# A change to a kernel

A Trainium2 kernel in raw Bass. Each change is traced through the code before it is run; then its result is given, and at the end why.

## The inputs

From the reference program:

~~~python
kernel_name = 'mk_flamingo_gated_d2_seqx_r8_8a2b3d'
~~~

The reference program's inputs, by name, type and shape:

~~~text
x: float32 [16, 64, 256]
ctx_1024: float32 [16, 64, 128]
mask_BxS2_bf1: bool [16, 64]
g_xattn: float32 [2]
g_ffn: float32 [2]
L0_xattn_Wq: float32 [256, 256]
L0_xattn_bq: float32 [256]
L0_xattn_Wk: float32 [128, 256]
L0_xattn_bk: float32 [256]
L0_xattn_Wv: float32 [128, 256]
L0_xattn_bv: float32 [256]
L0_xattn_Wkv_dca: float32 [128, 512]
L0_xattn_bkv_dca: float32 [512]
L0_xattn_qn_w: float32 [16]
L0_xattn_qn_b: float32 [16]
L0_xattn_kn_w: float32 [16]
L0_xattn_kn_b: float32 [16]
L0_xattn_kn_dca_w: float32 [16]
L0_xattn_kn_dca_b: float32 [16]
L0_xattn_Wo: float32 [256, 256]
L0_xattn_bo: float32 [256]
L0_ffn_gate_w: float32 [16, 256]
L0_ffn_Wg: float32 [16, 256, 64]
L0_ffn_Wu: float32 [16, 256, 64]
L0_ffn_Wd: float32 [16, 64, 256]
L0_ffn_sWg: float32 [256, 64]
L0_ffn_sWu: float32 [256, 64]
L0_ffn_sWd: float32 [64, 256]
L0_ffn_shared_gate_w: float32 [256, 1]
L1_xattn_Wq: float32 [256, 2048]
L1_xattn_Wk: float32 [128, 1024]
L1_xattn_Wv: float32 [128, 1024]
L1_xattn_Wo: float32 [2048, 256]
L1_ffn_lut: float32 [16]
L1_ffn_gate_idx: int32 [688, 256]
L1_ffn_up_idx: int32 [688, 256]
L1_ffn_down_idx: int32 [256, 688]
~~~

## The kernel

This version passes the check below. Parts that the changes do not touch are left out, as marked.

~~~python
from contextlib import ExitStack
import numpy as np
import concourse.bass as bass
from concourse import mybir
ALU = mybir.AluOpType
ACT = mybir.ActivationFunctionType
F32 = mybir.dt.float32
F32R = mybir.dt.float32r
BF16 = mybir.dt.bfloat16
I32 = mybir.dt.int32
U32 = mybir.dt.uint32
U8 = mybir.dt.uint8
AX = mybir.AxisListType.X
P = 128
B, S, D = 16, 64, 256
DV = 128
GROUPS = 4
TG = B * S // GROUPS
BG = TG // S
TILES = TG // P
DC = D // P
# ... lines 22 to 26 left out
E, F, TOPK = 16, 64, 4
EC = E * F // P
NL = E + 2
# ... lines 30 to 44 left out
GB = 2 * DC * 4 * F + 2 * D
NWS = DC * 2 * F + D + DC * NL
GCW = HG * D + HG // 2 * 2 * DV + HG * D
NCONST = P + 2 + E
NSEL = (EC + 1) * P
# ... lines 50 to 52 left out
    def up(self):
        self.n += 1
        return self.sem, 1
    def at(self, g, n):
        return self.sem, g * self.per_group + n
    def last(self, g):
        return self.at(g, self.n)
def build(nc, a):
    ctx = ExitStack()
    with ctx:
# ... lines 63 to 66 left out
        def signals(phase, **per_group):
            return {k: Signal(sem(f"{phase}_{k}"), n) for k, n in per_group.items()}
        ps = ctx.enter_context(nc.psum_tensor("ps", [P, 8, 512], F32))[:]
        x = sb("x", [P, GROUPS * TILES, D])
        ctx_T = sb("ctx_T", [P, B * S])
        ctx_n = sb("ctx_n", [P, TILES, DV])
        const = sb("const", [P, NCONST])
        ident, parity = const[:, 0:P], const[:, P:P + 2]
        iota = const[:, P + 2:P + 2 + E]
# ... lines 76 to 81 left out
        mask_rows = sb("mask_rows", [1, 2, TG], BF16)
# ... lines 83 to 90 left out
        xT_hi = sb("xT_hi", [P, DC, TG], F32R)
        xT_lo = sb("xT_lo", [P, DC, TG], F32R)
# ... lines 93 to 98 left out
        with nc.sbuf_tensor("workA", [P, 13248], F32) as early, \
                nc.sbuf_tensor("workAr", [P, 4 * TG + 2 * DC * TG], F32R) as early_r:
# ... lines 101 to 106 left out
        workr = sb("workr", [P, 8 * TG + NSEL], F32R)
# ... lines 108 to 126 left out
        def wB(w):
            v, n = w.rearrange("p (g n) -> p g n", g=GROUPS), DC * 4 * F
# ... lines 129 to 131 left out
        eg_hi, eu_hi, ed_hi = wB(wB_hi)
        eg_lo, eu_lo, ed_lo = wB(wB_lo)
        def wS(w):
            n = DC * 2 * F
            return (w[:, 0:n].rearrange("p (c n) -> p c n", c=DC), w[0:F, n:n + D],
                    w[:, n + D:].rearrange("p (c n) -> p c n", c=DC))
        sgu_hi, sd_hi, wr_hi = wS(wS_hi)
        sgu_lo, sd_lo, wr_lo = wS(wS_lo)
        def wF(w):
            n = DC * FC * P
            return (w[:, 0:n].rearrange("p (c n) -> p c n", c=DC), w[:, n:2 * n].rearrange("p (c n) -> p c n", c=DC),
                    w[:, 2 * n:2 * n + FC * D].rearrange("p (c n) -> p c n", c=FC))
        fg_hi, fu_hi, fd_hi = wF(wB_hi)
        fg_lo, fu_lo, fd_lo = wF(wB_lo)
        waited = sem("waited")
        const_in, gates_in, x_in, ctxT_in, vec_in, lut_in, mask_in = (
            sem(n) for n in ("const_in", "gates_in", "x_in", "ctxT_in", "vec_in", "lut_in", "mask_in"))
        wA_in, wS_in, sel_in, setup_pool, setup_act, setup_dve, out_done = (
            sem(n) for n in ("wA_in", "wS_in", "sel_in", "setup_pool", "setup_act", "setup_dve", "out_done"))
        front = signals("front", stat=4, var_ready=1, rstd_ready=1, xn_ready=2, xT_done=1, hi_ready=1, lo_ready=1)
        A = signals("A", dve=6, act=1, pool=2, ctx_hi=2, ctx_lo=2, kv_done=2, q_done=1, kv_ready=6, q_ready=1,
                    centred=1, squared=1, grp_var=1, grp_guess=1, scaled=1, qk_ready=2, qT_done=2, kT_ready=PAIRS0,
                    qx_ready=2, scores_done=2, maxed=4, shifted=4, exp_ready=2, summed=4, recip_ready=2,
                    probs_ready=4, pT_done=2, pT_ready=2, pv_done=1, an_ready=4, anT_done=1, an_hi=1, an_lo=1,
                    o_done=1, o_biased=1, x_done=1, prep_hi=1, prep_lo=1)
        A_prep_in = sem("A_prep_in")
        CH = EC + 1
        Bp = signals("B", dve=12, logits_done=1, shifted=1, exp_ready=1, gate_ready=1, comb_ready=2,
                     combT_done=1, combT_hi=1, combT_lo=1, gu_done=CH, tanh_ready=CH, h1=CH, h2=CH, bc_done=CH,
                     h3=CH, h_hi=CH, h_lo=CH, out_done=1, x_done=TILES, join_done=4, join_hi=4, join_lo=4)
        B_prep_in = sem("B_prep_in")
        C = signals("C", mask_ready=2, ctx_masked=TILES, cx_hi=1, cx_lo=1, q_done=2 * PAIRS1, q_ready=2 * PAIRS1,
                    scores_done=4, maxed=4, shifted=4, exp_ready=4, summed=4, recip_ready=4, probs_ready=4,
                    pT_done=4, pT_hi=4, pT_lo=4, z_done=2 * BG, z_hi=2 * BG, z_lo=2 * BG, out_done=2, x_done=2,
                    bits=4 * 3, level1=8 * 3, chosen=3 * 3, dec_hi=3, dec_lo=3)
# ... lines 167 to 173 stand in the diff
                dve.wait_ge(*front["stat"].at(f, t + 1))
                dve.sem_inc(waited, 1)
# ... lines 176 to 185 stand in the diff
        def turn(src, to):
            for c in range(DC):
                for t in range(TILES):
                    last = nc.tensor.transpose(ps[:, to, c * TG + t * P:c * TG + (t + 1) * P],
                                               src[:, t, c * P:(c + 1) * P], ident)
            return last
        def front_pe(pe, f, to):
            pe.wait_ge(*front["xn_ready"].at(f, TILES))
            turn(xn, to).then_inc(*front["xT_done"].up())
        def front_upper(act, f, to):
            act.wait_ge(*front["xT_done"].at(f, 1))
            nc.scalar.copy(split_tokens(xT_hi), ps[:, to, :]).then_inc(*front["hi_ready"].up())
        def front_lower(dve, f, to):
            dve.wait_ge(*front["hi_ready"].at(f, 1))
            nc.vector.tensor_tensor(split_tokens(xT_lo), ps[:, to, :], split_tokens(xT_hi).bitcast(F32),
                                    ALU.subtract).then_inc(*front["lo_ready"].up())
        def x_split(pe, f):
            pe.wait_ge(*front["hi_ready"].at(f, 1))
            pe.wait_ge(*front["lo_ready"].at(f, 1))
        def after(g):
            return (g + 1) % GROUPS
        def mm3(out, l_hi, l_lo, r_hi, r_lo, start, stop, loose=False):
            for i, (l, r) in enumerate(((l_hi, r_hi), (l_hi, r_lo), (l_lo, r_hi))):
                last = nc.tensor.matmul(out, l, r, start=start and i == 0, stop=stop and i == 2)
            return last
        take = carver(workA)
        qk = take(TILES * 2 * D)
        qk4 = qk.rearrange("p (t k n) -> p t k n", t=TILES, k=2)
        heads = qk.rearrange("p (h n) -> p h n", n=HD0)
        sq = take(TILES * 2 * D)
        probs = take(TILES * 1024).rearrange("p (t k n) -> p t k n", t=TILES, n=S)
        pT = take(TILES * 1024).rearrange("p (t k n) -> p t k n", t=TILES, n=P)
        vz = take(TILES * 8 * 2 * 32).rearrange("p (t k b n) -> p t k b n", t=TILES, k=8, b=2)
        vec, veck = take(NVEC), take(NVK)
        bq, bo, qn_w, qn_b = vec[:, 0:D], vec[:, D:2 * D], vec[:, 2 * D:2 * D + HD0], vec[:, 2 * D + HD0:]
        bkv, kn_w, kn_b = veck[:, 0:2 * D], veck[:, 2 * D:2 * D + HD0], veck[:, 2 * D + HD0:]
        vnext = take(TILES * D).rearrange("p (t n) -> p t n", t=TILES)
        kx = take(DC * BG * PAIRS0 * S).rearrange("p (k a n) -> p k a n", a=PAIRS0, n=S)
        qx = take(2 * DC * TG).rearrange("p (k h n) -> p k h n", h=2, n=S)
        an = take(TILES * D).rearrange("p (t n) -> p t n", t=TILES)
        gsum, gmean, gssq, gvar, gln, guess, gsq, gfix, grs = (take(64) for _ in range(9))
        mxA, smA, rcA = (take(64).rearrange("p (t n) -> p t n", t=TILES) for _ in range(3))
        take_r = carver(workAr)
        ctxm = [take_r(TG).rearrange("p (b n) -> p b n", b=BG) for _ in range(4)]
        aT_hi, aT_lo = (take_r(DC * TG).rearrange("p (c n) -> p c n", c=DC) for _ in range(2))
        def ctx_rows(g, lo, hi):
            return ctx_T[:, bass.ds(g * TG, TG)].rearrange("p (b n) -> p b n", b=BG)[:, :, lo:hi]
        def pe_A_kv(pe, n):
            pe.wait_ge(*A["ctx_hi"].at(n, 2))
            pe.wait_ge(*A["ctx_lo"].at(n, 2))
            for t in range(TILES):
                m = [c.rearrange("p b n -> p (b n)")[:, t * P:(t + 1) * P] for c in ctxm]
                mm3(ps[:, 4 + t, :], m[0], m[1], wkv_hi, wkv_lo, True, False)
                mm3(ps[:, 4 + t, :], m[2], m[3], wkvd_hi, wkvd_lo, False, True).then_inc(*A["kv_done"].up())
        def pe_A_q(pe, n):
            x_split(pe, n)
            pe.wait_ge(*A["kv_ready"].at(n, 2))
            for t in range(TILES):
                for c in range(DC):
                    last = mm3(ps[:, 4, t * D:(t + 1) * D], xT_hi[:, c, t * P:(t + 1) * P],
                               xT_lo[:, c, t * P:(t + 1) * P], wq_hi[:, c, :], wq_lo[:, c, :], c == 0, c == DC - 1)
            last.then_inc(*A["q_done"].up())
        def pe_A_turn(pe, n):
            pe.wait_ge(*A["qk_ready"].at(n, 2))
            for k in range(2):
                for c in range(DC):
                    for t in range(TILES):
                        last = nc.tensor.transpose(ps[:, 4 + k, c * TG + t * P:c * TG + (t + 1) * P],
                                                   qk4[:, t, k, c * P:(c + 1) * P], ident)
                last.then_inc(*A["qT_done"].up())
        def act_A_ctx(act, n):
            for i, (lo, hi) in enumerate(PARTS):
                nc.scalar.copy(ctxm[2 * i][:, :, lo:hi], ctx_rows(n, lo, hi)).then_inc(*A["ctx_hi"].up())
# ... lines 259 to 266 left out
        def act_A_qk(act, n):
# ... lines 268 to 272 left out
            for p in range(PAIRS0):
                r = slice(32 * p, 32 * p + 32)
                nc.scalar.copy(kx[r, :, p, :], ps[r, 5, :].rearrange("p (k n) -> p k n", n=S)
                               ).then_inc(*A["kT_ready"].up())
        def dve_A_ctx(dve, n):
            for i, (lo, hi) in enumerate(PARTS):
                dve.wait_ge(*A["ctx_hi"].at(n, i + 1))
                nc.vector.tensor_tensor(ctxm[2 * i + 1][:, :, lo:hi], ctx_rows(n, lo, hi),
                                        ctxm[2 * i][:, :, lo:hi].bitcast(F32), ALU.subtract
                                        ).then_inc(*A["ctx_lo"].up())
        def dve_A_kv(dve, n):
            for t in range(TILES):
                dve.wait_ge(*A["kv_done"].at(n, t + 1))
                nc.vector.tensor_tensor(qk4[:, t, 1, :], ps[:, 4 + t, 0:D], bkv[:, 0:D],
                                        ALU.add).then_inc(*A["kv_ready"].up())
                nc.vector.tensor_tensor(vnext[:, t, :], ps[:, 4 + t, D:2 * D], bkv[:, D:2 * D],
                                        ALU.add).then_inc(*A["kv_ready"].up())
        def dve_A_q(dve, n):
            dve.wait_ge(*A["q_done"].at(n, 1))
            nc.vector.tensor_tensor(qk4[:, :, 0, :], ps[:, 4, :].rearrange("p (t n) -> p t n", t=TILES),
                                    bc_mid(bq, TILES), ALU.add).then_inc(*A["q_ready"].up())
        def dve_A_mean(dve, n):
            dve.wait_ge(*A["kv_ready"].at(n, 4))
            dve.wait_ge(*A["q_ready"].at(n, 1))
            nc.vector.tensor_reduce(gsum, heads, AX, ALU.add).then_inc(*A["dve"].up())
            dve.wait_ge(*A["dve"].at(n, 1))
            nc.vector.tensor_scalar(gmean, gsum, 1.0 / HD0, None, ALU.mult).then_inc(*A["dve"].up())
            dve.wait_ge(*A["dve"].at(n, 2))
            nc.vector.tensor_tensor(heads, heads, bc_last(gmean, HD0), ALU.subtract).then_inc(*A["centred"].up())
        def dve_A_var(dve, n):
            dve.wait_ge(*A["squared"].at(n, 1))
            nc.vector.tensor_reduce(gssq, sq.rearrange("p (h n) -> p h n", n=HD0), AX, ALU.add
                                    ).then_inc(*A["dve"].up())
            dve.wait_ge(*A["dve"].at(n, 3))
            nc.vector.tensor_scalar(gvar, gssq, 1.0 / HD0, 1e-6, ALU.mult, ALU.add).then_inc(*A["grp_var"].up())
        def dve_A_scale(dve, n):
            dve.wait_ge(*A["grp_guess"].at(n, 1))
            nc.vector.tensor_tensor(gsq, guess, guess, ALU.mult).then_inc(*A["dve"].up())
            dve.wait_ge(*A["dve"].at(n, 4))
            nc.vector.scalar_tensor_tensor(out=gfix, in0=gsq, scalar=-0.5, in1=gvar, op0=ALU.mult,
                                           op1=ALU.mult).then_inc(*A["dve"].up())
            dve.wait_ge(*A["dve"].at(n, 5))
            nc.vector.scalar_tensor_tensor(out=grs, in0=gfix, scalar=1.5, in1=guess, op0=ALU.add,
                                           op1=ALU.mult).then_inc(*A["dve"].up())
            dve.wait_ge(*A["dve"].at(n, 6))
            nc.vector.tensor_tensor(heads, heads, bc_last(grs, HD0), ALU.mult).then_inc(*A["scaled"].up())
# ... lines 319 to 324 left out
        def pool_A_affine(pool, n):
            pool.wait_ge(*A["scaled"].at(n, 1))
            for i, ws in enumerate(((qn_w, kn_w), (qn_b, kn_b))):
                for k, w in enumerate(ws):
                    v = qk4[:, :, k, :].rearrange("p t (h n) -> p t h n", n=HD0)
                    wb = w.unsqueeze(1).unsqueeze(1).broadcast_to([P, TILES, H0, HD0])
                    if i == 0:
                        nc.gpsimd.tensor_tensor(v, v, wb, ALU.mult).then_inc(*A["pool"].up())
                    else:
                        pool.wait_ge(*A["pool"].at(n, k + 1))
                        nc.gpsimd.tensor_tensor(v, v, wb, ALU.add).then_inc(*A["qk_ready"].up())
# ... lines 336 to 346 left out
        def pe_A_probs(pe, g, t):
            pe.wait_ge(*A["probs_ready"].at(g, 2 * t + 2))
            for k in range(8):
                last = nc.tensor.transpose(ps[:, 2 * t + k // 4, k % 4 * P:(k % 4 + 1) * P],
                                           probs[:, t, 2 * k:2 * k + 2, :].rearrange("p a b -> p (a b)"), ident)
# ... lines 352 to 364 left out
        def pe_A_out(pe, g):
            pe.wait_ge(*A["an_hi"].at(g, 1))
            pe.wait_ge(*A["an_lo"].at(g, 1))
            for t in range(TILES):
                for c in range(DC):
                    last = mm3(ps[:, 1, t * D:(t + 1) * D], aT_hi[:, c, t * P:(t + 1) * P],
# ... lines 371 to 376 left out
        def act_A_probs(act, g, t):
            act.wait_ge(*A["pT_done"].at(g, t + 1))
            nc.scalar.copy(split_tokens(pT[:, t]), split_tokens(ps[:, 2 * t:2 * t + 2, :])
                           ).then_inc(*A["pT_ready"].up())
        def act_A_an(act, g):
            act.wait_ge(*A["pv_done"].at(g, 1))
            for b in range(2):
                for h in range(2):
                    src = ps[S * h:S * h + S, 6:8, :].rearrange("p t (k b h n) -> p (t k) b h n", b=2, h=2, n=HD0)
                    dst = an[S * b:S * b + S].rearrange("p t (k h n) -> p (t k) h n", k=8, h=2)
                    nc.scalar.copy(dst[:, :, h, :], src[:, :, b, h, :]).then_inc(*A["an_ready"].up())
        def act_A_upper(act, g):
            act.wait_ge(*A["anT_done"].at(g, 1))
            nc.scalar.copy(split_tokens(aT_hi), ps[:, 0, :]).then_inc(*A["an_hi"].up())
        def act_A_prep(act, g):
            act.wait_ge(A_prep_in, g * 16 + 16)
            nc.scalar.copy(wB_hi[:, bass.ds(g * GB, GB)], stage[:, 0:GB]).then_inc(*A["prep_hi"].up())
        def dve_A_shift(dve, g, t):
            dve.wait_ge(*A["scores_done"].at(g, t + 1))
            s = split_tokens(ps[:, 2 * t:2 * t + 2, :]).rearrange("p (k n) -> p k n", n=S)
            for i, (lo, hi) in enumerate(PARTS):
                nc.vector.tensor_reduce(mxA[:, t, 16 * i:16 * i + 16], s[:, :, lo:hi], AX,
                                        ALU.max).then_inc(*A["maxed"].up())
            for i, (lo, hi) in enumerate(PARTS):
                dve.wait_ge(*A["maxed"].at(g, 2 * t + i + 1))
                nc.vector.tensor_tensor(probs[:, t, :, lo:hi], s[:, :, lo:hi],
                                        bc_last(mxA[:, t, 16 * i:16 * i + 16], hi - lo),
                                        ALU.subtract).then_inc(*A["shifted"].up())
        def dve_A_sum(dve, g, t):
            dve.wait_ge(*A["exp_ready"].at(g, t + 1))
            for i, (lo, hi) in enumerate(PARTS):
                nc.vector.tensor_reduce(smA[:, t, 16 * i:16 * i + 16], probs[:, t, :, lo:hi], AX,
                                        ALU.add).then_inc(*A["summed"].up())
# ... lines 410 to 415 left out
        def dve_A_add(dve, g):
            dve.wait_ge(*A["o_done"].at(g, 1))
            nc.vector.tensor_tensor(an, ps[:, 1, :].rearrange("p (t n) -> p t n", t=TILES), bc_mid(bo, TILES),
                                    ALU.add).then_inc(*A["o_biased"].up())
# ... lines 420 to 422 left out
            nc.vector.scalar_tensor_tensor(out=xg, in0=an, scalar=tg[:, 0:1], in1=xg, op0=ALU.mult,
                                           op1=ALU.add).then_inc(*A["x_done"].up())
        def pool_A_scale(pool, g, t):
            pool.wait_ge(*A["recip_ready"].at(g, t + 1))
            for i, (lo, hi) in enumerate(PARTS):
                v = probs[:, t, :, lo:hi]
                nc.gpsimd.tensor_tensor(v, v, bc_last(rcA[:, t, 16 * i:16 * i + 16], hi - lo),
                                        ALU.mult).then_inc(*A["probs_ready"].up())
# ... lines 431 to 488 left out
        def dve_A_start(dve):
            front_dve(dve, 0, 0)
# ... lines 491 to 498 left out
        def dve_A(dve, g, more):
            n = g + 1
            if more:
                front_dve(dve, n, n)
# ... lines 503 to 520 left out
            else:
                dve.wait_ge(*A["x_done"].at(g, 1))
                front_dve(dve, n, 0)
                front_lower(dve, n, 7)
            dve.wait_ge(*A["x_done"].at(g, 1))
        def pool_A_start(pool):
            front_pool(pool, 0)
            pool_A_affine(pool, 0)
        def pool_A(pool, g, more):
            n = g + 1
            if more:
                front_pool(pool, n)
            pool_A_scale(pool, g, 0)
            pool_A_scale(pool, g, 1)
            if more:
                pool_A_affine(pool, n)
            pool_A_prep(pool, g)
            if not more:
                front_pool(pool, n)
            pool.wait_ge(*A["x_done"].at(g, 1))
        def sp_A(sp, g):
            sp.dma_start(stage[:, 0:GB], a["wB"][bass.ds(g, 1)].rearrange("o p n -> p (o n)")).then_inc(A_prep_in, 16)
            sp.wait_ge(A_prep_in, g * 16 + 16)
            sp.sem_inc(waited, 1)
            sp.wait_ge(*A["x_done"].at(g, 1))
            sp.sem_inc(waited, 1)
        take = carver(work)
        lgs = take(TILES * NL).rearrange("p (t n) -> p t n", t=TILES)
        m8, ixf = (take(TILES * 8).rearrange("p (t n) -> p t n", t=TILES) for _ in range(2))
        ix = take(TILES * 8).bitcast(U32).rearrange("p (t n) -> p t n", t=TILES)
        ex, chosen, wsel = (take(TILES * E).rearrange("p (t n) -> p t n", t=TILES) for _ in range(3))
# ... lines 552 to 563 stand in the diff
        wo1 = stage[:, HG * D + HG * DV:GCW].rearrange("p (h n) -> p h n", h=HG)
# ... lines 565 to 597 stand in the diff
                pe.wait_ge(*Bp["h_hi"].at(g, k + 1))
                pe.wait_ge(*Bp["h_lo"].at(g, k + 1))
# ... lines 600 to 698 stand in the diff
            for t in range(TILES):
                nc.vector.max(m8[:, t, :], lgs[:, t, 0:E]).then_inc(*Bp["dve"].up())
            dve.wait_ge(*Bp["dve"].last(g))
            nc.vector.tensor_tensor(ex, lgs[:, :, 0:E], m8[:, :, 0:1].broadcast_to([P, TILES, E]),
                                    ALU.subtract).then_inc(*Bp["shifted"].up())
            for t in range(TILES):
                nc.vector.max_index(ix[:, t, :], m8[:, t, :], lgs[:, t, 0:E]).then_inc(*Bp["dve"].up())
            dve.wait_ge(*Bp["dve"].last(g))
            nc.vector.tensor_copy(ixf, ix).then_inc(*Bp["dve"].up())
            dve.wait_ge(*Bp["dve"].last(g))
            nc.vector.tensor_tensor(eq, iota.unsqueeze(1).unsqueeze(3).broadcast_to([P, TILES, E, TOPK]),
                                    ixf[:, :, 0:TOPK].unsqueeze(2).broadcast_to([P, TILES, E, TOPK]),
                                    ALU.is_equal).then_inc(*Bp["dve"].up())
            dve.wait_ge(*Bp["dve"].last(g))
            nc.vector.tensor_reduce(chosen, eq, AX, ALU.add).then_inc(*Bp["dve"].up())
            dve.wait_ge(*Bp["dve"].last(g))
            dve.wait_ge(*Bp["exp_ready"].at(g, 1))
            nc.vector.tensor_tensor(wsel, ex, chosen, ALU.mult).then_inc(*Bp["dve"].up())
            dve.wait_ge(*Bp["dve"].last(g))
            nc.vector.tensor_reduce(wsum, wsel, AX, ALU.add).then_inc(*Bp["dve"].up())
            dve.wait_ge(*Bp["dve"].last(g))
            nc.vector.reciprocal(wrec, wsum).then_inc(*Bp["dve"].up())
            dve.wait_ge(*Bp["dve"].last(g))
            nc.vector.tensor_scalar(whalf, wrec, 0.5, None, ALU.mult).then_inc(*Bp["dve"].up())
            dve.wait_ge(*Bp["dve"].last(g))
            nc.vector.tensor_tensor(comb[:, :, 0:E], wsel, bc_last(whalf, E), ALU.mult).then_inc(*Bp["comb_ready"].up())
            dve.wait_ge(*Bp["gate_ready"].at(g, 1))
            nc.vector.tensor_scalar(comb[:, :, E], sgate, 0.25, 0.25, ALU.mult, ALU.add).then_inc(*Bp["comb_ready"].up())
            gated(0)
# ... lines 728 to 742 stand in the diff
                xt = x[:, g * TILES + t, :]
                nc.vector.scalar_tensor_tensor(out=xt, in0=ps[:, 6 + t, 0:D], scalar=tg[:, 1:2], in1=xt,
                                               op0=ALU.mult, op1=ALU.add).then_inc(*Bp["x_done"].up())
            dve.wait_ge(*Bp["x_done"].at(g, TILES))
        def pool_B(pool, g):
            front_pool(pool, 5 + g)
# ... lines 749 to 755 stand in the diff
            sp.dma_start(stage, a["wC"][bass.ds(g, 1)].rearrange("o p n -> p (o n)")).then_inc(B_prep_in, 16)
            sp.wait_ge(B_prep_in, g * 16 + 16)
            sp.sem_inc(waited, 1)
            sp.wait_ge(*Bp["x_done"].at(g, TILES))
            sp.sem_inc(waited, 1)
        take = carver(work)
        qt = take(PAIRS1 * 2 * TG).rearrange("p (j b h n) -> p j b h n", j=PAIRS1, b=BG, h=2)
        pC = take(2 * 512).rearrange("p (s k n) -> p s k n", s=2, k=8)
        mxC, smC, rcC = (take(4 * 8).rearrange("p (s n) -> p s n", s=4) for _ in range(3))
        bits = take(4 * RMAX).bitcast(I32).rearrange("p (b n) -> p b n", b=4)
        lev = take(8 * RMAX).rearrange("p (j n) -> p j n", j=8)
        take_r = carver(workr)
        pT_hi, pT_lo = (take_r(TILES * 512).rearrange("p (t n) -> p t n", t=TILES) for _ in range(2))
        cx_hi, cx_lo = (take_r(TILES * DV).rearrange("p (t n) -> p t n", t=TILES) for _ in range(2))
        z_hi, z_lo = (shared_r[:, i * HALF * TG:(i + 1) * HALF * TG].rearrange("p (h n) -> p h n", h=HALF)
                      for i in range(2))
        idx = stage[:, 0:sum(ROUNDS)].bitcast(I32)
        ctx_g = stage[:, sum(ROUNDS):sum(ROUNDS) + TG]
        def decoded(w, g, r):
            if r < 2:
                return w[r][:, :, bass.ds(g * IG, IG)]
            return w[2][:, :, bass.ds(g * DG, DG)]
        def shape_r(v, r):
            return v.rearrange("p (c n) -> p c n", c=DC if r < 2 else FC)
        def pe_C(pe, g):
            x_split(pe, 8 + g)
            def queries(u):
                for j in range(PAIRS1):
# ... lines 784 to 786 left out
                    for h in range(2):
                        hh = 2 * n + h
                        for c in range(DC):
                            last = mm3(ps[:, 1 + n % 2, h * TG:(h + 1) * TG], wM_hi[:, hh, c * DV:(c + 1) * DV],
                                       wM_lo[:, hh, c * DV:(c + 1) * DV], xT_hi[:, c, :], xT_lo[:, c, :],
# ... lines 792 to 808 left out
            def mix(u):
                for s in range(2):
# ... lines 811 to 814 left out
                    for k in range(4):
                        last = nc.tensor.transpose(ps[:, 5, k * P:(k + 1) * P],
                                                   pC[:, s, 2 * k:2 * k + 2, :].rearrange("p a b -> p (a b)"), ident)
# ... lines 818 to 820 left out
                for t in range(TILES):
                    for b in range(2):
# ... lines 823 to 826 left out
                        mm3(ps[:, 6 + b, :], cx_hi[r, t, :], cx_lo[r, t, :], pT_hi[r, t, :], pT_lo[r, t, :],
                            True, True).then_inc(*C["z_done"].up())
            def output(u):
# ... lines 830 to 832 left out
                for t in range(TILES):
                    for h in range(HALF):
                        hh = u * HALF + h
                        last = mm3(ps[:, 0, t * D:(t + 1) * D], z_hi[:, h, t * P:(t + 1) * P],
# ... lines 837 to 849 left out
        def act_C(act, g):
            def queries(u):
                for j in range(PAIRS1):
# ... lines 853 to 856 left out
                    nc.scalar.copy(qt[:, j].rearrange("p b h n -> p h b n"),
# ... lines 858 to 864 left out
            def upper_probs(u):
                for s in range(2):
                    act.wait_ge(*C["pT_done"].at(g, 2 * u + s + 1))
                    dst = pT_hi.rearrange("p t (j n) -> p t j n", j=PAIRS1)[:, :, 2 * s:2 * s + 2, :]
                    nc.scalar.copy(dst.rearrange("p t j n -> p j t n"),
                                   ps[:, 5, :].rearrange("p (j t n) -> p j t n", j=2, t=2)).then_inc(*C["pT_hi"].up())
            def upper_z(u):
                for k in range(BG):
# ... lines 873 to 875 left out
                    nc.scalar.copy(z_hi[:, :, k * S:(k + 1) * S],
# ... lines 877 to 879 left out
            nc.scalar.copy(split_tokens(cx_hi), split_tokens(ctx_n)).then_inc(*C["cx_hi"].up())
# ... lines 881 to 885 left out
            for r in range(3):
                act.wait_ge(*C["chosen"].at(g, 3 * r + 3))
                nc.scalar.copy(decoded((fg_hi, fu_hi, fd_hi), g, r), shape_r(lev[:, 0, 0:ROUNDS[r]], r)
# ... lines 889 to 893 left out
        def dve_C(dve, g):
            front_dve(dve, 9 + g, after(g))
            nc.vector.tensor_scalar(mask_rows, mask_row8[:, bass.ds(g * TG, TG)].unsqueeze(1)
                                    .broadcast_to([1, 2, TG]), -1.0, MASKED, ALU.add, ALU.mult
                                    ).then_inc(*C["mask_ready"].up())
            nc.vector.tensor_copy(ctx_g, ctx_T[:, bass.ds(g * TG, TG)]).then_inc(*C["mask_ready"].up())
            dve.wait_ge(C_nat_in, g * 16 + 16)
            for t in range(TILES):
                nc.vector.tensor_scalar(ctx_n[:, t, :], ctx_n[:, t, :], mask_n[:, bass.ds(g * TILES + t, 1)], None,
                                        ALU.mult).then_inc(*C["ctx_masked"].up())
# ... lines 904 to 914 left out
            def sums(u):
                for s in range(2):
                    n = 2 * u + s
                    dve.wait_ge(*C["exp_ready"].at(g, n + 1))
                    nc.vector.tensor_reduce(smC[:, n, :], pC[:, s], AX, ALU.add).then_inc(*C["summed"].up())
                    dve.wait_ge(*C["summed"].at(g, n + 1))
                    nc.vector.reciprocal(rcC[:, n, :], smC[:, n, :]).then_inc(*C["recip_ready"].up())
            def lower_probs(u):
                for s in range(2):
                    dve.wait_ge(*C["pT_hi"].at(g, 2 * u + s + 1))
                    lo, hi = (v.rearrange("p t (j n) -> p t j n", j=PAIRS1)[:, :, 2 * s:2 * s + 2, :]
                              .rearrange("p t j n -> p j t n") for v in (pT_lo, pT_hi))
                    nc.vector.tensor_tensor(lo, ps[:, 5, :].rearrange("p (j t n) -> p j t n", j=2, t=2),
# ... lines 928 to 935 left out
            def add(u):
# ... lines 937 to 940 left out
                nc.vector.scalar_tensor_tensor(out=xg, in0=ps[:, 0, :].rearrange("p (t n) -> p t n", t=TILES),
                                               scalar=tg[:, 2:3], in1=xg, op0=ALU.mult,
                                               op1=ALU.add).then_inc(*C["x_done"].up())
            def decode(r):
# ... lines 945 to 954 left out
                for i, step in enumerate((1, 2, 4)):
# ... lines 956 to 976 left out
            add(0)
# ... lines 978 to 980 left out
            add(1)
            dve.wait_ge(*C["x_done"].at(g, 2))
        def pool_C(pool, g):
            front_pool(pool, 9 + g)
            def scale(u):
                for s in range(2):
                    n = 2 * u + s
                    pool.wait_ge(*C["recip_ready"].at(g, n + 1))
                    nc.gpsimd.tensor_tensor(pC[:, s], pC[:, s], bc_last(rcC[:, n, :], S),
                                            ALU.mult).then_inc(*C["probs_ready"].up())
            def level1(r):
# ... lines 992 to 996 left out
                for j in range(8):
                    nc.gpsimd.tensor_scalar(lev[:, j, 0:n], bits[:, 0, 0:n], lut_step[:, j:j + 1],
                                            lut[:, 2 * j:2 * j + 1], ALU.mult, ALU.add).then_inc(*C["level1"].up())
# ... lines 1000 to 1022 left out
        take = carver(work)
        fth, fh1, fh3 = ([take(TG), take(TG)] for _ in range(3))
        take_r = carver(workr)
        fh_hi, fh_lo = ([take_r(TG), take_r(TG)] for _ in range(2))
        def rows_D(k):
            return P if k < FC - 1 else FLAST
        def pe_D(pe, g):
            x_split(pe, 12 + g)
            def gate_up(k):
                if k >= 2:
                    pe.wait_ge(*Dp["h3"].at(g, k - 1))
                for i, (w_hi, w_lo) in enumerate(((fg_hi, fg_lo), (fu_hi, fu_lo))):
                    for c in range(DC):
                        last = mm3(ps[:, 3 + k % 2, i * TG:(i + 1) * TG], w_hi[:, c, k * P:(k + 1) * P],
                                   w_lo[:, c, k * P:(k + 1) * P], xT_hi[:, c, :], xT_lo[:, c, :], c == 0, c == DC - 1)
                last.then_inc(*Dp["gu_done"].up())
            def down(k):
                n = rows_D(k)
                pe.wait_ge(*Dp["h_hi"].at(g, k + 1))
                pe.wait_ge(*Dp["h_lo"].at(g, k + 1))
                for t in range(TILES):
                    last = mm3(ps[:, 6 + t, 0:D], fh_hi[k % 2][0:n, t * P:(t + 1) * P],
                               fh_lo[k % 2][0:n, t * P:(t + 1) * P], fd_hi[0:n, k, :], fd_lo[0:n, k, :],
                               k == 0, k == FC - 1)
                return last
            gate_up(0)
            gate_up(1)
            down(0)
            for k in range(2, FC):
                gate_up(k)
                down(k - 1)
            front_pe(pe, 13 + g, 0)
            down(FC - 1).then_inc(*Dp["out_done"].up())
            pe.wait_ge(*Dp["x_done"].at(g, TILES))
        def act_D(act, g):
            def tanh(k):
                n = rows_D(k)
                act.wait_ge(*Dp["gu_done"].at(g, k + 1))
                nc.scalar.activation(fth[k % 2][0:n], ps[0:n, 3 + k % 2, 0:TG], ACT.Tanh,
                                     scale=0.5).then_inc(*Dp["tanh_ready"].up())
            def upper(k):
                n = rows_D(k)
                act.wait_ge(*Dp["h3"].at(g, k + 1))
                nc.scalar.copy(fh_hi[k % 2][0:n], fh3[k % 2][0:n]).then_inc(*Dp["h_hi"].up())
            tanh(0)
            tanh(1)
            upper(0)
            for k in range(2, FC):
                tanh(k)
                upper(k - 1)
            upper(FC - 1)
            front_upper(act, 13 + g, 0)
            act.wait_ge(*Dp["x_done"].at(g, TILES))
        def dve_D(dve, g):
            front_dve(dve, 13 + g, after(g))
            for k in range(FC):
                n = rows_D(k)
                dve.wait_ge(*Dp["tanh_ready"].at(g, k + 1))
                nc.vector.scalar_tensor_tensor(out=fh1[k % 2][0:n], in0=fth[k % 2][0:n], scalar=1.0,
                                               in1=ps[0:n, 3 + k % 2, 0:TG], op0=ALU.add,
                                               op1=ALU.mult).then_inc(*Dp["h1"].up())
                dve.wait_ge(*Dp["h1"].at(g, k + 1))
                nc.vector.scalar_tensor_tensor(out=fh3[k % 2][0:n], in0=fh1[k % 2][0:n], scalar=0.5,
                                               in1=ps[0:n, 3 + k % 2, TG:2 * TG], op0=ALU.mult,
                                               op1=ALU.mult).then_inc(*Dp["h3"].up())
            front_lower(dve, 13 + g, 0)
            dve.wait_ge(*Dp["out_done"].at(g, 1))
            for t in range(TILES):
                xt = x[:, g * TILES + t, :]
                nc.vector.scalar_tensor_tensor(out=xt, in0=ps[:, 6 + t, 0:D], scalar=tg[:, 3:4], in1=xt,
                                               op0=ALU.mult, op1=ALU.add).then_inc(*Dp["x_done"].up())
            dve.wait_ge(*Dp["x_done"].at(g, TILES))
        def pool_D(pool, g):
            front_pool(pool, 13 + g)
            for k in range(FC):
                n = rows_D(k)
                pool.wait_ge(*Dp["h_hi"].at(g, k + 1))
                nc.gpsimd.tensor_tensor(fh_lo[k % 2][0:n], fh3[k % 2][0:n], fh_hi[k % 2][0:n].bitcast(F32),
                                        ALU.subtract).then_inc(*Dp["h_lo"].up())
# ... lines 1102 to 1108 left out
        def _(sp):
# ... lines 1110 to 1114 left out
            for b in range(2):
                for (lo, hi), v in zip(PARTS, (a["vec_main"], a["vec_last"])):
                    sp.dma_start(veck[b * S + lo:b * S + hi, :], v.partition_broadcast(hi - lo)).then_inc(vec_in, 16)
# ... lines 1118 to 1123 left out
            sp.dma_start(stage[0:E + 1, 0:NSEL], a["sel"]).then_inc(sel_in, 16)
# ... lines 1125 to 1136 left out
        def _(pe):
# ... lines 1138 to 1152 left out
        def _(act):
            act.wait_ge(wA_in, 16)
            nc.scalar.copy(wA_hi, stage[:, 0:NWA]).then_inc(setup_act, 1)
            act.wait_ge(gates_in, 16)
            nc.scalar.activation(tg, gates, ACT.Tanh).then_inc(setup_act, 1)
            act.wait_ge(wS_in, 16)
            nc.scalar.copy(wS_hi, stage[:, GB:GB + NWS]).then_inc(setup_act, 1)
            act.wait_ge(sel_in, 16)
            nc.scalar.copy(sel.rearrange("p k n -> p (k n)"), stage[0:E + 1, 0:NSEL]).then_inc(setup_act, 1)
# ... lines 1162 to 1175 left out
        def _(dve):
# ... lines 1177 to 1206 left out
        def _(pool):
            nc.gpsimd.memset(expo, -0.5).then_inc(setup_pool, 1)
            nc.gpsimd.memset(workAr[:, 0:4 * TG].bitcast(F32), 0.0).then_inc(setup_pool, 1)
# ... lines 1210 to 1226 left out
def laid_out(i):
    f = {}
    f["x"] = i["x"].reshape(GROUPS * TILES, P, D)
    c = i["ctx_1024"].reshape(B * S, DV)
    f["ctx_T"] = c.T
    f["ctx_n"] = c.reshape(GROUPS * TILES, P, DV)
# ... lines 1233 to 1244 left out
    for w in (i["L0_ffn_Wg"], i["L0_ffn_Wu"]):
        parts.append(w.reshape(GROUPS, 4, DC, P, F).transpose(0, 3, 2, 1, 4).reshape(GROUPS, P, -1))
# ... lines 1247 to 1254 left out
    k, v = (i[n].reshape(DV, GROUPS, HG // 2, HD1).transpose(1, 3, 2, 0).reshape(GROUPS, P, -1)
# ... lines 1256 to 1258 left out
    up = [i[n].T.reshape(DC, P, GROUPS, IG).transpose(2, 1, 0, 3).reshape(GROUPS, P, -1)
          for n in ("L1_ffn_gate_idx", "L1_ffn_up_idx")]
# ... lines 1261 to 1271 left out
    const[:, P + 2:P + 2 + E] = np.arange(E)
    f["const"] = const
    sel = np.zeros((E + 1, EC + 1, P), np.float32)
    for k_ in range(EC):
        for e in range(2):
            sel[2 * k_ + e, k_, e * F:(e + 1) * F] = 1
    sel[E, EC, :] = 1
    f["sel"] = sel.reshape(E + 1, NSEL)
# ... lines 1280 to 1291 left out
~~~

## The check

Each version is built for the chip and then run in the instruction-level simulator with its race detector on. The run must end, and the outputs must be finite and agree with the reference within bounds. A version can fail by a data race, a semaphore race, a deadlock, NaN or inf, wrong values, a read of memory that it has not written, or a refusal by the build. The simulator fills memory that was never written with NaN and refuses most reads of bytes that still belong to an earlier tile.

## Change 1, to the kernel above

~~~diff
--- before.py
+++ after.py
@@ -167,7 +167,7 @@
         C_nat_in, C_idx_in = sem("C_nat_in"), sem("C_idx_in")
         Dp = signals("D", gu_done=FC, tanh_ready=FC, h1=FC, h3=FC, h_hi=FC, h_lo=FC, out_done=1,
                      x_done=TILES)
-        def front_dve(dve, f, g):
+        def front_stats(dve, f, g):
             for t in range(TILES):
                 nc.vector.bn_stats(stats[:, t, :], x[:, g * TILES + t, :]).then_inc(*front["stat"].up())
             for t in range(TILES):
@@ -176,10 +176,14 @@
                 nc.vector.bn_aggr(mv[:, t, :], stats[:, t, :]).then_inc(*front["stat"].up())
             dve.wait_ge(*front["stat"].at(f, 4))
             nc.vector.tensor_scalar(ve, mv[:, :, 1], 1e-5, None, ALU.add).then_inc(*front["var_ready"].up())
+        def front_norm(dve, f, g):
             dve.wait_ge(*front["rstd_ready"].at(f, 1))
             for t in range(TILES):
                 nc.vector.tensor_scalar(xn[:, t, :], x[:, g * TILES + t, :], mv[:, t, 0:1], rstd[:, t:t + 1],
                                         ALU.subtract, ALU.mult).then_inc(*front["xn_ready"].up())
+        def front_dve(dve, f, g):
+            front_stats(dve, f, g)
+            front_norm(dve, f, g)
         def front_pool(pool, f):
             pool.wait_ge(*front["var_ready"].at(f, 1))
             nc.gpsimd.tensor_tensor(rstd, ve, expo, ALU.pow).then_inc(*front["rstd_ready"].up())
@@ -552,12 +556,13 @@
         comb = take(TILES * (E + 1)).rearrange("p (t n) -> p t n", t=TILES)
         eq = take(TILES * E * TOPK).rearrange("p (t n k) -> p t n k", t=TILES, k=TOPK)
         wsum, wrec, whalf, sgate = (take(TILES) for _ in range(4))
-        th, h1, h2, h3 = ([take(TG), take(TG)] for _ in range(4))
+        th, h1, h2, h3 = ([take(TG) for _ in range(3)] for _ in range(4))
         take_r = carver(workr)
-        h_hi, h_lo = ([take_r(TG), take_r(TG)] for _ in range(2))
+        h_hi, h_lo = ([take_r(TG) for _ in range(3)] for _ in range(2))
         combT_hi, combT_lo = (take_r(TG)[0:E + 1] for _ in range(2))
         sel = take_r((EC + 1) * P)[0:E + 1].rearrange("p (k n) -> p k n", k=EC + 1)
-        BC_BANK = (5, 1)
+        logits = ps[:, 7, TG:TG + TILES * NL]
+        combT = ps[0:E + 1, 6, TG:2 * TG]
         wqT, wkT = stage[:, 0:HG * D].rearrange("p (h n) -> p h n", h=HG), \
             stage[:, HG * D:HG * D + HG // 2 * DV].rearrange("p (h n) -> p h n", h=HG // 2)
         wvT = stage[:, HG * D + HG // 2 * DV:HG * D + HG * DV].rearrange("p (h n) -> p h n", h=HG // 2)
@@ -565,33 +570,39 @@
         JOIN = ((wM_hi, wM_lo), (wM_hi, wM_lo), (wN_hi, wN_lo), (wN_hi, wN_lo))
         def rows_B(k):
             return P if k < EC else F
+        def gate_of(k):
+            return ps[:, (3, 4, 1)[k % 3], 0:TG]
+        def up_of(k):
+            return ps[:, (3, 4, 1)[k % 3], TG:2 * TG]
         def up_B(k):
-            return ps[:, 3 + k % 2, TG:2 * TG] if k < EC else ps[F:2 * F, 3 + k % 2, 0:TG]
+            return up_of(k) if k < EC else gate_of(k)[F:2 * F]
+        def spread_of(k):
+            return ps[:, (5, 2)[k % 2], 0:TG]
         def pe_B(pe, g):
             x_split(pe, 4 + g)
             for t in range(TILES):
                 for c in range(DC):
-                    last = mm3(ps[:, 1, t * NL:(t + 1) * NL], xT_hi[:, c, t * P:(t + 1) * P],
+                    last = mm3(logits[:, t * NL:(t + 1) * NL], xT_hi[:, c, t * P:(t + 1) * P],
                                xT_lo[:, c, t * P:(t + 1) * P], wr_hi[:, c, :], wr_lo[:, c, :], c == 0, c == DC - 1)
             last.then_inc(*Bp["logits_done"].up())
             def gate_up(k):
-                if k >= 2:
-                    pe.wait_ge(*Bp["h2"].at(g, k - 1))
+                if k >= 3:
+                    pe.wait_ge(*Bp["h2"].at(g, k - 2))
                 if k < EC:
                     col = slice(k % 2 * P, k % 2 * P + P)
-                    for i, (w_hi, w_lo) in enumerate(((eg_hi, eg_lo), (eu_hi, eu_lo))):
+                    for o, w_hi, w_lo in ((gate_of(k), eg_hi, eg_lo), (up_of(k), eu_hi, eu_lo)):
                         for c in range(DC):
-                            last = mm3(ps[:, 3 + k % 2, i * TG:(i + 1) * TG], w_hi[:, k // 2, c, col],
+                            last = mm3(o, w_hi[:, k // 2, c, col],
                                        w_lo[:, k // 2, c, col], xT_hi[:, c, :], xT_lo[:, c, :], c == 0, c == DC - 1)
                 else:
                     for c in range(DC):
-                        last = mm3(ps[:, 3 + k % 2, 0:TG], sgu_hi[:, c, :], sgu_lo[:, c, :], xT_hi[:, c, :],
+                        last = mm3(gate_of(k), sgu_hi[:, c, :], sgu_lo[:, c, :], xT_hi[:, c, :],
                                    xT_lo[:, c, :], c == 0, c == DC - 1)
                 last.then_inc(*Bp["gu_done"].up())
             def spread(k):
                 if k >= 2:
                     pe.wait_ge(*Bp["h3"].at(g, k - 1))
-                o = ps[:, BC_BANK[k % 2], 0:TG]
+                o = spread_of(k)
                 nc.tensor.matmul(o, sel[:, k, :], combT_hi, start=True, stop=False)
                 nc.tensor.matmul(o, sel[:, k, :], combT_lo, start=False, stop=True).then_inc(*Bp["bc_done"].up())
             def down(k):
@@ -600,99 +611,104 @@
                 n = rows_B(k)
                 d_hi, d_lo = (ed_hi[:, k // 2, k % 2, :], ed_lo[:, k // 2, k % 2, :]) if k < EC else (sd_hi, sd_lo)
                 for t in range(TILES):
-                    last = mm3(ps[:, 6 + t, 0:D], h_hi[k % 2][0:n, t * P:(t + 1) * P],
-                               h_lo[k % 2][0:n, t * P:(t + 1) * P], d_hi, d_lo, k == 0, k == EC)
+                    last = mm3(ps[:, 6 + t, 0:D], h_hi[k % 3][0:n, t * P:(t + 1) * P],
+                               h_lo[k % 3][0:n, t * P:(t + 1) * P], d_hi, d_lo, k == 0, k == EC)
                 return last
             def join(r):
                 if r == 0:
                     pe.wait_ge(B_prep_in, g * 16 + 16)
-                if r >= 2:
-                    pe.wait_ge(*Bp["join_lo"].at(g, r - 1))
+                if r:
+                    pe.wait_ge(*Bp["join_lo"].at(g, r))
                 for i in range(2):
                     h = 2 * (r % 2) + i
                     for c in range(DC) if r < 2 else ():
-                        last = nc.tensor.matmul(ps[:, 2 * (r % 2), i * D + c * DV:i * D + (c + 1) * DV],
+                        last = nc.tensor.matmul(ps[:, 0, i * D + c * DV:i * D + (c + 1) * DV],
                                                 wqT[:, h, c * P:(c + 1) * P], wkT[:, h // 2, :], start=True, stop=True)
                     if r >= 2:
-                        last = nc.tensor.matmul(ps[:, 2 * (r % 2), i * D:(i + 1) * D], wvT[:, h // 2, :],
+                        last = nc.tensor.matmul(ps[:, 0, i * D:(i + 1) * D], wvT[:, h // 2, :],
                                                 wo1[:, h, :], start=True, stop=True)
                 last.then_inc(*Bp["join_done"].up())
             gate_up(0)
             gate_up(1)
             join(0)
+            gate_up(2)
             pe.wait_ge(*Bp["comb_ready"].at(g, 2))
             for t in range(TILES):
-                last = nc.tensor.transpose(ps[0:E + 1, 2, t * P:(t + 1) * P], comb[:, t, :], ident)
+                last = nc.tensor.transpose(combT[:, t * P:(t + 1) * P], comb[:, t, :], ident)
             last.then_inc(*Bp["combT_done"].up())
             pe.wait_ge(*Bp["combT_hi"].at(g, 1))
             pe.wait_ge(*Bp["combT_lo"].at(g, 1))
             spread(0)
             spread(1)
-            down(0)
-            for k in range(2, EC + 1):
+            for k in range(3, EC + 1):
                 gate_up(k)
-                spread(k)
-                if k in (2, 4, 6):
+                down(k - 3)
+                spread(k - 1)
+                if k in (3, 5, 7):
                     join(k // 2)
-                down(k - 1)
-            pe.wait_ge(*Bp["join_lo"].at(g, 3))
+            down(EC - 2)
+            spread(EC)
+            pe.wait_ge(*Bp["join_lo"].at(g, 4))
             front_pe(pe, 5 + g, 0)
+            down(EC - 1)
             down(EC).then_inc(*Bp["out_done"].up())
             pe.wait_ge(*Bp["x_done"].at(g, TILES))
         def act_B(act, g):
             def tanh(k):
                 act.wait_ge(*Bp["gu_done"].at(g, k + 1))
                 n = rows_B(k)
-                nc.scalar.activation(th[k % 2][0:n], ps[0:n, 3 + k % 2, 0:TG], ACT.Tanh,
+                nc.scalar.activation(th[k % 3][0:n], gate_of(k)[0:n], ACT.Tanh,
                                      scale=0.5).then_inc(*Bp["tanh_ready"].up())
             def upper(k):
                 act.wait_ge(*Bp["h3"].at(g, k + 1))
                 n = rows_B(k)
-                nc.scalar.copy(h_hi[k % 2][0:n], h3[k % 2][0:n]).then_inc(*Bp["h_hi"].up())
+                nc.scalar.copy(h_hi[k % 3][0:n], h3[k % 3][0:n]).then_inc(*Bp["h_hi"].up())
             def join(r):
                 act.wait_ge(*Bp["join_done"].at(g, r + 1))
                 w = JOIN[r][0][:, bass.ds(g * HG + 2 * (r % 2), 2), :]
-                nc.scalar.copy(w, ps[:, 2 * (r % 2), :].rearrange("p (h n) -> p h n", h=2)).then_inc(*Bp["join_hi"].up())
+                nc.scalar.copy(w, ps[:, 0, :].rearrange("p (h n) -> p h n", h=2)).then_inc(*Bp["join_hi"].up())
             tanh(0)
-            tanh(1)
-            join(0)
             act.wait_ge(*Bp["shifted"].at(g, 1))
             nc.scalar.activation(ex, ex, ACT.Exp).then_inc(*Bp["exp_ready"].up())
             nc.scalar.activation(sgate, lgs[:, :, E], ACT.Tanh, scale=0.5).then_inc(*Bp["gate_ready"].up())
+            tanh(1)
+            join(0)
+            tanh(2)
             act.wait_ge(*Bp["combT_done"].at(g, 1))
-            nc.scalar.copy(combT_hi, ps[0:E + 1, 2, 0:TG]).then_inc(*Bp["combT_hi"].up())
+            nc.scalar.copy(combT_hi, combT).then_inc(*Bp["combT_hi"].up())
             upper(0)
-            for k in range(2, EC + 1):
+            for k in range(3, EC + 1):
                 tanh(k)
-                if k in (2, 4, 6):
+                upper(k - 2)
+                if k in (3, 5, 7):
                     join(k // 2)
-                upper(k - 1)
+            upper(EC - 1)
             front_upper(act, 5 + g, 0)
             upper(EC)
             act.wait_ge(*Bp["x_done"].at(g, TILES))
         def dve_B(dve, g):
-            front_dve(dve, 5 + g, after(g))
+            front_stats(dve, 5 + g, after(g))
             def gated(k):
                 n = rows_B(k)
                 dve.wait_ge(*Bp["tanh_ready"].at(g, k + 1))
-                nc.vector.scalar_tensor_tensor(out=h1[k % 2][0:n], in0=th[k % 2][0:n], scalar=1.0,
-                                               in1=ps[0:n, 3 + k % 2, 0:TG], op0=ALU.add,
+                nc.vector.scalar_tensor_tensor(out=h1[k % 3][0:n], in0=th[k % 3][0:n], scalar=1.0,
+                                               in1=gate_of(k)[0:n], op0=ALU.add,
                                                op1=ALU.mult).then_inc(*Bp["h1"].up())
                 dve.wait_ge(*Bp["h1"].at(g, k + 1))
-                nc.vector.tensor_tensor(h2[k % 2][0:n], h1[k % 2][0:n], up_B(k), ALU.mult).then_inc(*Bp["h2"].up())
+                nc.vector.tensor_tensor(h2[k % 3][0:n], h1[k % 3][0:n], up_B(k), ALU.mult).then_inc(*Bp["h2"].up())
             def weighted(k):
                 n = rows_B(k)
                 dve.wait_ge(*Bp["h2"].at(g, k + 1))
                 dve.wait_ge(*Bp["bc_done"].at(g, k + 1))
-                nc.vector.tensor_tensor(h3[k % 2][0:n], h2[k % 2][0:n], ps[0:n, BC_BANK[k % 2], 0:TG],
+                nc.vector.tensor_tensor(h3[k % 3][0:n], h2[k % 3][0:n], spread_of(k)[0:n],
                                         ALU.mult).then_inc(*Bp["h3"].up())
             def join(r):
                 dve.wait_ge(*Bp["join_hi"].at(g, r + 1))
                 hi, lo = (w[:, bass.ds(g * HG + 2 * (r % 2), 2), :] for w in JOIN[r])
-                nc.vector.tensor_tensor(lo, ps[:, 2 * (r % 2), :].rearrange("p (h n) -> p h n", h=2),
+                nc.vector.tensor_tensor(lo, ps[:, 0, :].rearrange("p (h n) -> p h n", h=2),
                                         hi.bitcast(F32), ALU.subtract).then_inc(*Bp["join_lo"].up())
             dve.wait_ge(*Bp["logits_done"].at(g, 1))
-            nc.vector.tensor_copy(lgs, ps[:, 1, 0:TILES * NL].rearrange("p (t n) -> p t n", t=TILES)
+            nc.vector.tensor_copy(lgs, logits.rearrange("p (t n) -> p t n", t=TILES)
                                   ).then_inc(*Bp["dve"].up())
             dve.wait_ge(*Bp["dve"].last(g))
             dve.sem_inc(waited, 1)
@@ -728,15 +744,18 @@
             gated(1)
             join(0)
             dve.wait_ge(*Bp["combT_hi"].at(g, 1))
-            nc.vector.tensor_tensor(combT_lo, ps[0:E + 1, 2, 0:TG], combT_hi.bitcast(F32),
+            nc.vector.tensor_tensor(combT_lo, combT, combT_hi.bitcast(F32),
                                     ALU.subtract).then_inc(*Bp["combT_lo"].up())
+            gated(2)
             weighted(0)
-            weighted(1)
-            for k in range(2, EC + 1):
+            front_norm(dve, 5 + g, after(g))
+            for k in range(3, EC + 1):
+                weighted(k - 2)
                 gated(k)
-                if k in (2, 4, 6):
+                if k in (3, 5, 7):
                     join(k // 2)
-                weighted(k)
+            weighted(EC - 1)
+            weighted(EC)
             front_lower(dve, 5 + g, 0)
             dve.wait_ge(*Bp["out_done"].at(g, 1))
             for t in range(TILES):
@@ -749,7 +768,7 @@
             for k in range(EC + 1):
                 n = rows_B(k)
                 pool.wait_ge(*Bp["h_hi"].at(g, k + 1))
-                nc.gpsimd.tensor_tensor(h_lo[k % 2][0:n], h3[k % 2][0:n], h_hi[k % 2][0:n].bitcast(F32),
+                nc.gpsimd.tensor_tensor(h_lo[k % 3][0:n], h3[k % 3][0:n], h_hi[k % 3][0:n].bitcast(F32),
                                         ALU.subtract).then_inc(*Bp["h_lo"].up())
             pool.wait_ge(*Bp["x_done"].at(g, TILES))
         def sp_B(sp, g):
~~~

### Trace

1. Hunks in order.
 - `front_dve` splits into `front_stats` (stats, mv, ve, `var_ready`) and `front_norm` (`rstd_ready` wait, xn, `xn_ready`); it still calls both.
 - B buffers th, h1, h2, h3 (work) and h_hi, h_lo (workr) go from two to three slots. sel and combT move up in workr. `logits` goes to bank 7 columns 256..291, `combT` to bank 6 columns 256..511.
 - Gate/up banks become 3, 4, 1 by k%3; spread banks 5, 2 by k%2.
 - PE: `h2` wait at k-2 from k=3, joins all in bank 0 waiting `join_lo` r, new order.
 - ACT: exp and sgate before `tanh(1)`, new loop. DVE: stats early, norm after `weighted(0)`, new loop. Pool: k%3.

2. Space. workr is `8 * TG + NSEL` = 2048 + 1152 = 3200 words. The carve is 6·256 + 2·256 + 1152 = 3200, an exact fit. work now needs 350 + 12·256 = 3422 words. Phase C carves 2048 + 1024 + 96 + 12·RMAX from the same tensor, that is 3168 + 12·RMAX. RMAX would only need to be 22, and `ROUNDS[0]` splits into DC·IG with several 128-row chunks, so it is far larger. It fits.

3. Does sel at its new place still hold setup data? ACT writes `sel` under the same name, so the offset follows. Its neighbours in the carve, combT and h_*, end where it starts. Where workr sits against workA is in omitted lines; the verdict does not rest on that.

4. Front split. `mv` is complete behind `stat` at 4 on DVE, and `ve` behind `var_ready`. Pool's `front_pool(pool, 5 + g)` is its first act and needs only `var_ready`. Norm then waits `rstd_ready`. Nothing in between rewrites mv, rstd or x of group after(g). PE's `front_pe` waits `xn_ready` 2. No cycle.

5. Bank 7 at the start. The last A front splits bank 7 (`front_lower(dve, n, 7)`). Could the logits overwrite it? `x_split(pe, 4 + g)` waits `hi_ready` and `lo_ready`, so both readers are done. In later groups, bank 7 was read by the x update, and PE waited `x_done` 2. Closed.

6. Bank 7 and bank 6 against down. `down(0)` has start=True, which on the whole 2 KiB bank clears has_written bits but not data, as the Trainium skill's PSUM page says. The logits have been copied by DVE before comb exists, and PE waited `comb_ready` 2. combT is read by ACT, then by DVE after `combT_hi`; PE waits both before spread(0). After `down(0)` no other group enters banks 6 and 7 until down(8), so accumulation from k=0 to 8 keeps its bits, and no engine collides there.

7. Gate banks. k=0,1,2 use banks 3, 4, 1; the previous group's readers are behind `x_done`. k=3 waits `h2` 1, meaning gated(0) has finished with bank 3, and h1 waited tanh(0). k=5 waits `h2` 3, gated(2), bank 1. k=8 waits `h2` 6, gated(5), bank 1. For k=8 the up half is partitions 64..127 of bank 1, columns 0..255, written by the sgu matmul with 128 columns. Correct.

8. Spread banks. spread(2) into bank 5 waits `h3` 1, weighted(0). spread(8) waits `h3` 7, weighted(6), bank 5. `weighted` reads `spread_of(k)`, the same map.

9. Join bank. join(0) follows x_split, so bank 0 is free of the front. join(1), (2), (3) at k=3, 5, 7 wait `join_lo` 1, 2, 3. front_pe into bank 0 waits `join_lo` 4. DVE reads only after `join_hi`, so ACT and DVE never share the bank at once.

10. Slot reuse at depth three. th: tanh(3) waits `gu_done` 4, whose matmuls waited h2 of gated(0). h3: weighted(k) waits `bc_done` k+1. spread(k) sits after down(k-2), which waited `h_hi` and `h_lo` k-1; at k=3 that is chunk 1, beyond the needed chunk 0; at k=8, down(6). h_hi: upper(k) waits `h3` k+1, behind spread(k), behind down(k-3); the Trainium skill says matmuls complete in program order, so those reads are over. h_lo waits `h_hi`, same chain. h2: gated(3) overwrites slot 0 read by weighted(0) earlier on the same DVE queue, with norm, weighted(1) and h1 of chunk 3 between; before that write gated(3) waits `h1` 4, the increment of a DVE instruction issued after weighted(0), so that read is over. k=6: weighted(3) stands in trip 5, gated(6) in trip 6, with its wait for `h1` 7.

11. Coverage. DVE weighted: 0, then 1..6, then 7, 8. gated: 0, 1, 2, then 3..8. ACT tanh 0, 1, 2, 3..8; upper 0, 1..6, 7, 8. PE spread 0, 1, 2..7, 8; down 0..5, 6, 7, 8. Each signal gets its 9 in index order; joins are four everywhere.

12. Cycle search, prologue. PE: gates 0, 1, join 0, gate 2, then `comb_ready`. DVE needs `exp_ready`; ACT gives it after tanh(0), which needs gate 0. ACT's `shifted` wait needs logits only. gated(1) needs tanh(1), join(0) needs ACT's join(0); both precede tanh(2), which needs gate 2, not blocked by comb. ACT then meets `combT_done`, DVE makes combT_lo, PE goes on to spread(0). gated(2), weighted(0), upper(0) resolve.

13. Middle, k=5. PE gate_up(5) needs gated(2). down(2) needs upper(2), in ACT trip 4 after tanh(4); weighted(2), in DVE trip 4, needs spread(2) of PE trip 3. spread(4) needs weighted(2). ACT upper(3) needs weighted(3), head of DVE trip 5, needing spread(3) of PE trip 4. join(2) comes last in PE's trip, and both consumers reach it after tanh(5)/gated(5). No cycle.

14. Tail. down(6) needs upper(6), ACT trip 8. spread(8) needs `h3` 7. weighted(7), (8) follow spreads 7, 8. front_pe needs join 3 and xn. ACT upper(7), then front_upper on `xT_done`, then upper(8); down(7) and down(8) come after front_pe, needing only those. xT_hi is overwritten after `xT_done`, which follows gate_up(8) on PE. Clean.

15. The riskiest new access is h_hi/h3 slot reuse with down delayed three chunks; `bc_done` behind `down(k - 2)` closes it. The second is bank 7 logits, closed by x_split and `comb_ready`. No fault remains; the forecast is a pass.

Verdict before the run: it passes the check (chance of passing: 90 in 100).

### Result

The version passed the check.

## Why change 1 passed

A near version failed with a data race:

~~~text
PsumBankConflict: PSUM bank conflict (core 0): DVE READ(ps) and the earlier PE WRITE(ps) both use PSUM bank 5, partitions 0-31, and nothing orders them: the earlier instruction is PE instruction #434 and engine DVE is only synchronized with PE instructions through #432.
Prior Instruction I-523 :  PE Matmult out=[dt.float32@ps_set+2816:[[4096, 128], [1, 256]]] in=[dt.float32r@workr_set+1792:[[3200, 17], [1, 256]], dt.float32r@workr_set+2176:[[3200, 17], [1, 128]]] start_tensor_calc=False stop_tensor_calc=True tile_size=(32, 128) tile_position=(0, 0)  update:S[B_bc_done]++1
[cut]
~~~

From that version to this one (the hunks that bear on the fault; 6 others are left out):

~~~diff
--- before.py
+++ after.py
@@ -578,5 +578,5 @@
             return up_of(k) if k < EC else gate_of(k)[F:2 * F]
         def spread_of(k):
-            return ps[:, 5, k % 2 * TG:(k % 2 + 1) * TG]
+            return ps[:, (5, 2)[k % 2], 0:TG]
         def pe_B(pe, g):
             x_split(pe, 4 + g)
@@ -618,13 +618,13 @@
                 if r == 0:
                     pe.wait_ge(B_prep_in, g * 16 + 16)
-                if r >= 2:
-                    pe.wait_ge(*Bp["join_lo"].at(g, r - 1))
+                if r:
+                    pe.wait_ge(*Bp["join_lo"].at(g, r))
                 for i in range(2):
                     h = 2 * (r % 2) + i
                     for c in range(DC) if r < 2 else ():
-                        last = nc.tensor.matmul(ps[:, 2 * (r % 2), i * D + c * DV:i * D + (c + 1) * DV],
+                        last = nc.tensor.matmul(ps[:, 0, i * D + c * DV:i * D + (c + 1) * DV],
                                                 wqT[:, h, c * P:(c + 1) * P], wkT[:, h // 2, :], start=True, stop=True)
                     if r >= 2:
-                        last = nc.tensor.matmul(ps[:, 2 * (r % 2), i * D:(i + 1) * D], wvT[:, h // 2, :],
+                        last = nc.tensor.matmul(ps[:, 0, i * D:(i + 1) * D], wvT[:, h // 2, :],
                                                 wo1[:, h, :], start=True, stop=True)
                 last.then_inc(*Bp["join_done"].up())
@@ -668,5 +667,5 @@
                 act.wait_ge(*Bp["join_done"].at(g, r + 1))
                 w = JOIN[r][0][:, bass.ds(g * HG + 2 * (r % 2), 2), :]
-                nc.scalar.copy(w, ps[:, 2 * (r % 2), :].rearrange("p (h n) -> p h n", h=2)).then_inc(*Bp["join_hi"].up())
+                nc.scalar.copy(w, ps[:, 0, :].rearrange("p (h n) -> p h n", h=2)).then_inc(*Bp["join_hi"].up())
             tanh(0)
             act.wait_ge(*Bp["shifted"].at(g, 1))
@@ -708,5 +706,5 @@
                 dve.wait_ge(*Bp["join_hi"].at(g, r + 1))
                 hi, lo = (w[:, bass.ds(g * HG + 2 * (r % 2), 2), :] for w in JOIN[r])
-                nc.vector.tensor_tensor(lo, ps[:, 2 * (r % 2), :].rearrange("p (h n) -> p h n", h=2),
+                nc.vector.tensor_tensor(lo, ps[:, 0, :].rearrange("p (h n) -> p h n", h=2),
                                         hi.bitcast(F32), ALU.subtract).then_inc(*Bp["join_lo"].up())
             dve.wait_ge(*Bp["logits_done"].at(g, 1))
~~~

The tightest place is the spread/weighted pipeline. PE issues `spread(0)` and `spread(1)` back to back, and of these two DVE's `weighted(0)` waits only for the first, by `bc_done` 1 (its other wait, `h2` 1, is on DVE's own work). So `spread(1)` may still be writing while `weighted(0)` reads.

Here `ps[:, (5, 2)[k % 2], 0:TG]` puts them in banks 5 and 2. The next writer of bank 5, `spread(2)`, waits for `h3` 1, which is `weighted(0)` finished. `spread(8)` waits for `h3` 7, which is `weighted(6)`.

The near version used two halves of bank 5. Its message names the write at 2816 = 5·512 + 256, with operands at 1792 (`combT_lo`) and 2176 = 2048 + 128 (`sel[:, 1, :]`). That is the second matmul of `spread(1)`, PE #434. DVE was synchronized only through #432. The DVE instruction is not named; `weighted(0)` is likely.

Disjoint columns do not help. The Trainium skill's PSUM page says accesses by two engines collide per bank and quadrant, and the message applies the same rule by bank and partitions.

Bank 2 is free for the odd spreads because every join now writes and is read at `ps[:, 0, ...]`. The wait `join_lo` r keeps each join behind the previous join's last reader. combT sits in bank 6.

The trace in hindsight. The forecast was right. Steps 8 and 9 decided it: spread reuse waits on `h3`, and every join is in bank 0 behind `join_lo`. Step 8 gave only the reuse of bank 5. It did not say that `spread(1)` can run during `weighted(0)`'s read, nor list bank 2's other users, and step 15 ranked slot reuse above this. Step 2 relied on left-out sizes of `work`, `RMAX` and `ROUNDS`. Step 3 left the placement of `workr` against the phase A memory open. The simulator's pass settles those two doubts for the check; a chip was not run.

To carry over. When a double-buffered PSUM result that one engine writes ahead of another's read is moved, check that the two buffers lie in different banks and not only in different columns, and that no other stage still uses the second bank.
